# A change to a kernel

A Trainium2 kernel in raw Bass. Each change is traced through the code before it is run; then its result is given, and at the end why.

## The inputs

From the reference program:

~~~python
kernel_name = 'mk_adaln_ffn_d1_seqx_r4_7f282e'
_drawn_inputs = setup_inputs
def setup_inputs(seed: int=0):
    np.random.seed(seed)
    _w = jnp.asarray
    def _rec_inputs():
        import jax
        import jax.numpy as jnp
        _rk = jax.random.key(seed)
        x = -7.109e-05 + 0.9999 * jax.random.normal(jax.random.fold_in(_rk, 1), (32, 64, 1024), jnp.float32)
        _lenS = 64 - jax.random.randint(jax.random.fold_in(_rk, 7), (32,), 0, max(1, 64 // 4) + 1, jnp.int32)
        _lenS2 = 64 - jax.random.randint(jax.random.fold_in(_rk, 8), (32,), 0, max(1, 64 // 4) + 1, jnp.int32)
        itok_B_0_15 = jax.random.randint(jax.random.fold_in(_rk, 11), (32,), 0, 16, jnp.int32)
        return (x, itok_B_0_15)
    x, itok_B_0_15 = _rec_inputs()
    def _L0_cond_setup():
        import jax, jax.numpy as jnp
        import numpy as np
        B, C, T = (64, 64, 1024)
        S, D = (16, 64)
        key = jax.random.key(seed)
        k1, k2, k3 = jax.random.split(key, 3)
        x = jax.random.normal(k1, (B, C, T), dtype=jnp.float32)
        condition = jax.random.randint(k2, (B,), 0, S, dtype=jnp.int64)
        bound = float(np.sqrt(6.0 / C))
        weights = jax.random.uniform(k3, (S, C, D), dtype=jnp.float32, minval=-bound, maxval=bound)
        return {'x': x, 'condition': condition, 'weights': weights}
    _L0_cond_all = _L0_cond_setup()
    _L0_cond_in = {k: v for k, v in _L0_cond_all.items() if k in ('weights',)}
    del _L0_cond_all
    def _L0_ffn_setup():
        import jax, jax.numpy as jnp
        import numpy as np
        B, S, D, F = (4, 512, 1024, 4096)
        key = jax.random.key(seed)
        k = jax.random.split(key, 5)
        scale_in = 1.0 / np.sqrt(D)
        scale_out = 1.0 / np.sqrt(F)
        return {'input': jax.random.normal(k[0], (B, S, D), dtype=jnp.float32), 'inter_w': jax.random.normal(k[1], (D, F), dtype=jnp.float32) * scale_in, 'inter_b': jax.random.normal(k[2], (F,), dtype=jnp.float32) * 0.02, 'output_w': jax.random.normal(k[3], (F, D), dtype=jnp.float32) * scale_out, 'output_b': jax.random.normal(k[4], (D,), dtype=jnp.float32) * 0.02}
    _L0_ffn_all = _L0_ffn_setup()
    _L0_ffn_in = {k: v for k, v in _L0_ffn_all.items() if k in ('inter_w', 'inter_b', 'output_w', 'output_b')}
    del _L0_ffn_all
    return {'x': x, 'itok_B_0_15': itok_B_0_15, 'L0_cond_weights': _L0_cond_in['weights'], 'L0_ffn_inter_w': _L0_ffn_in['inter_w'], 'L0_ffn_inter_b': _L0_ffn_in['inter_b'], 'L0_ffn_output_w': _L0_ffn_in['output_w'], 'L0_ffn_output_b': _L0_ffn_in['output_b']}
def setup_inputs(seed=0):
    import zlib
    import numpy as np
    out = dict(_drawn_inputs(seed))
    spreads = {}
    factors = {'L0_ffn_inter_b': 5.585, 'L0_ffn_output_b': 3.976}
    for name, (base, spread) in spreads.items():
        noise = np.random.default_rng([zlib.crc32(name.encode()), seed]).standard_normal(out[name].shape)
        drawn = base * np.exp(spread * noise) if base else spread * noise
        out[name] = jnp.asarray(drawn.astype(out[name].dtype))
    for name, factor in factors.items():
        out[name] = (out[name] * factor).astype(out[name].dtype)
    return out
~~~

## The kernel

This version passes the check below. Parts that the changes do not touch are left out, as marked.

~~~python
from contextlib import ExitStack
import concourse.bass as bass
from concourse import mybir
F32 = mybir.dt.float32
F32R = mybir.dt.float32r
I32 = mybir.dt.int32
ALU = mybir.AluOpType
ACT = mybir.ActivationFunctionType
P = 128
BANK = 512
KIB = 1024
BASE = 1152
PRODUCTS = 7
FRESH = (0, 1, 5)
ROLE = (0, 1, 0, 1, 0, 1, 0)
RANK = 26
TARGETS = ((("10", 1),), (("01", 1),), (("30", -1),), (("00", 1), ("30", 1)), (("00", -1),),
           (("31", 1),), (("30", 1), ("31", 1)), (("21", -1),), (("01", -1),), (("31", -1),),
           (("20", -1), ("30", -1), ("31", -1)), (("30", -1),), (("10", 1), ("31", 1)), (), (("00", -1),), (("20", -1),),
           (("00", 1), ("01", 1), ("10", -1), ("11", -1)), (("01", -1), ("11", 1)), (("10", 1), ("11", 1)), (("21", 1),),
           (("20", 1),), (("00", -1), ("30", -1)), (("11", -1), ("21", 1)), (("11", -1), ("21", 1)), (("10", -1),),
           (("21", -1),))
FRESH2 = (0, 1, 6, 7, 8, 10, 17, 18, 19, 20, 21, 25)
P_PART = (0, 1, 15, 16, 4, None, 3, None, 5, None, 6, 7, None, None, 8, 6, 9, 10, 11, 12, None, 2, 13, 12, 14, 13)
Q_PART = (None, None, None, None, None, 0, None, 1, None, 2, 3, 4, 3, 5, None, 6, None, 3, 7, 8, 7, None, 7, None, None, 9)
P_PARTS, Q_PARTS = 17, 10
SUM_0 = (15, 16, 4)
SUM_2 = (3,)
BUFFER = (0, 1, 0, 0, 3, 0, 2, 0, 1, 2, 0, 6, 5, 2, 1, 4, 3, 0, 2, 5, 0, 3, 0, 2, 1, 0)
MIX = {2: 0, 3: 1, 6: 2, 5: 3, 7: 4, 9: 5, 10: 6, 11: 7, 13: 8, 17: 9, 14: 10, 18: 11, 20: 12, 21: 13, 22: 14, 23: 15, 24: 16, 25: 17}
B2_LATER = {"10": 12, "01": 8}
def adds(t):
    return 2 * sum(len(TARGETS[u]) for u in range(t + 1))
def build(nc, x, itok, cond_w, w1, b1, w2, b2, out):
    B, C, D = x.shape
    SETS = cond_w.shape[0]
    F = w1.shape[1]
    PER = P // C
    PASSES = 2
    TILES = B // PER // PASSES
    KB = D // P
    KH = KB // 2
    GROUP = 512
    NG = F // GROUP
    GROUPS = PASSES * NG
    CHUNKS = 2 * PRODUCTS
    S1STEPS = GROUPS * CHUNKS
    KS = NG
    RING = 3
    WARM = 11
    HRING = 5
    PAIRS = RANK * KS // 2
    TB = 4
    NPART = 10
    assert (PER, TILES, KB, NG, PASSES) == (2, 8, 8, 8, 2)
    x_tok = x.rearrange("(h j s) c t -> h (s c) j t", h=PASSES, s=PER)
    out_tok = out.rearrange("(h j s) c t -> h (s c) j t", h=PASSES, s=PER)
    cond_sets = cond_w.rearrange("s c d -> c s d")
    w1_v = w1.rearrange("(k p) f -> p k f", p=P)
    w2_v = w2.rearrange("(g r p) d -> r p g d", r=4, p=P)
    p_mem = nc.dram_tensor("p_mem", [P_PARTS, NG // 2, P, 2, BANK], F32, kind="Internal").ap()
    q_mem = nc.dram_tensor("q_mem", [Q_PARTS, NG // 2, P, 2, BANK], F32, kind="Internal").ap()
    y_raw_mem = nc.dram_tensor("y_raw_mem", [KH, P, 4, BANK], F32, kind="Internal").ap()
    y_mem = nc.dram_tensor("y_mem", [PRODUCTS, P, 2, KH, BANK], F32, kind="Internal").ap()
    with ExitStack() as ctx:
        def at(name, kib, shape, dt=F32):
            return nc.alloc_sbuf_tensor_at(name, [P, *shape], dt, offset=BASE + int(kib * KIB))
        def sem(name):
            return ctx.enter_context(nc.semaphore(name))
        w2_buf = [at(f"w2_buf{i}", k, [KS, BANK]) for i, k in enumerate((0, 16, 32, 48, 96, 128, 200))]
        OUT = {b: at(f"out{b}", k, [TB, BANK]) for b, k in
               (("10", 64), ("01", 72), ("30", 80), ("00", 88), ("31", 144), ("21", 152), ("20", 184), ("11", 192))}
        y = [at(f"y{i}", 16 * i, [2, KH, BANK], F32R) for i in range(PRODUCTS)]
        y_whole = {i: at(f"y_whole{i}", 16 * i + 8, [KH, BANK]) for i in (2, 3, 4, 5, 6)}
        b11 = t1_y = y_whole[2]
        b22 = y_whole[3]
# ... lines 77 to 79 left out
        w1_raw = [at("w1_raw0", 128, [KB, GROUP]), at("w1_raw1", 112, [KB, GROUP])]
        c11, c12, c22, c21 = (at(n, 144 + 4 * i, [2, BANK]) for i, n in enumerate(("c11", "c12", "c22", "c21")))
        g11, g12, g22, g21 = (at(n, 184 + 4 * i, [2, BANK]) for i, n in enumerate(("g11", "g12", "g22", "g21")))
        x1 = [at(f"x1_{j}", k, [D]) for j, k in enumerate((112, 116, 120, 124, 156, 216, 200, 184))]
        lhs = [at(f"lhs{i}", 160 + 4 * i, [2, BANK], F32R) for i in range(RING)]
        rhs = [at(f"rhs{i}", 172 + 4 * i, [2, BANK], F32R) for i in range(RING)]
        s4_w, s1_w, s2_w = (at(n, 172 + 4 * i, [KH, 2 * P]) for i, n in enumerate(("s4_w", "s1_w", "s2_w")))
        x0 = at("x0", 172, [TILES, D])
        y1_stage = [at(f"y1_stage{i}", 188 + 4 * i, [KB, P]) for i in range(2)]
        h_raw = [at(f"h_raw{i}", k, [2, BANK]) for i, k in enumerate((112, 116, 120, 124, 216))]
        part = [at(f"part{i}", 200 + 2 * i, [BANK]) for i in range(NPART)]
        part_second = {8: at("part8_second", 156, [BANK]), 9: at("part9_second", 158, [BANK])}
        y1_in = at("y1_in", 184, [4, BANK])
        y1_out = [at(f"y1_out{i}", 192 + 4 * i, [2, BANK], F32R) for i in range(2)]
        cond_all = at("cond_all", 204, [SETS, C])[0:C]
        wdiag = at("wdiag", 208, [PASSES * TILES, P])
# ... lines 96 to 100 left out
        ps = ctx.enter_context(nc.psum_tensor("ps", [P, 8, BANK], F32))
# ... lines 102 to 106 left out
        x1_in = [sem(f"x1_in{j}") for j in range(TILES)]
        x_in = {b: sem(f"x_in{b}") for b in OUT}
        b2_in = {b: sem(f"b2_in{b}") for b in OUT}
        w1_in = [[sem(f"w1_in{i}{k}") for k in range(2)] for i in range(2)]
        w2_in = [sem(f"w2_in{i}") for i in range(6)]
# ... lines 112 to 121 left out
        summed_0, summed_2 = sem("summed_0"), sem("summed_2")
        out_done, out_ended = sem("out_done"), sem("out_ended")
        ones_made = sem("ones_made")
        wdiag_zero = sem("wdiag_zero")
# ... lines 126 to 131 left out
        tile_done = sem("tile_done")
# ... lines 133 to 151 left out
        mixed = sem("mixed")
        acc_added = sem("acc_added")
        y1_t = sem("y1_t")
        y1_split = sem("y1_split")
        block = ctx.enter_context(nc.Block())
        def by_runs(columns):
            return columns.rearrange("p (b a) -> p a b", a=2)
        def runs(kept):
            return kept.rearrange("p (a b) -> p a b", a=2)
        def by_pairs(kept):
            return kept.rearrange("p (a b) -> p b a", a=2)
        def blk(b):
            return slice(b * P, (b + 1) * P)
        def step1(n, c):
            return n * CHUNKS + c
        def step2(t, q=0):
            return S1STEPS + t * KS + q
        def rhs_n(t, q=0):
            return t * KS + q
        def columns_of(n):
            return n if n < NG else 2 * NG - 1 - n
        def raw_of(n):
            return columns_of(n) % 2
        def w1_loads(n, k):
            if n <= NG:
                return min(n, NG - 1) // 2 + 1
            return NG // 2 + (n - NG + 1) // 2 - (k if n % 2 else 0)
        def sums_up_to(n):
            return n + 1 if n < NG else n
        def bank1(n, role, p):
            return 4 * (n % 2) + 2 * role + p
        def bank2(t, tb):
            return 4 * (t % 2) + tb
        def w1_part(n, c):
            i, p = divmod(c, 2)
            raw = w1_raw[raw_of(n)]
            lo, hi = slice(p * P, (p + 1) * P), slice((2 + p) * P, (3 + p) * P)
            return (raw[:, 0:KH, lo], s1_w[:, :, lo], s2_w[:, :, lo], s4_w[:, :, lo],
                    raw[:, 0:KH, hi], raw[:, KH:KB, lo], raw[:, KH:KB, hi])[i]
        def split1(s, part):
            return lhs[s % RING][:, part, :].rearrange("p (k f) -> p k f", k=KH)
        def w2_part(t, q):
            return w2_buf[BUFFER[t]][:, q, :]
        def h_part(t, q):
            return h_raw[(t * KS + q) // 2 % HRING][:, q % 2, :]
        def summed(n):
            return P_PART[2 * n // KS] is not None and Q_PART[2 * n // KS] is not None
        def sums(n):
            return sum(summed(i) for i in range(n % HRING, n + 1, HRING))
        def sum_tiles(n):
            return (c11, c12) if n % 2 == 0 else (c12, c11)
        def blocks(n):
            return (*sum_tiles(n), c22, c21) if n < NG - 1 else (g11, g12, g22, g21)
        def part_of(k, n):
            return part_second[k] if n >= NG and k in part_second else part[k]
        def kept(k, n):
            first, second = {4: (32, 16), 7: (16, 0), 8: (32, 0)}.get(k, (16, 16))
            return first * min(n, NG) + second * max(n - NG, 0)
        def wait_kept(engine, k, n):
            if n > NG and k == 8:
                engine.wait_ge(summed_0, 16 * len(SUM_0) * (n - NG))
            elif n > NG and k == 7:
                engine.wait_ge(summed_2, 16 * len(SUM_2) * (n - NG))
            elif n > 0:
                engine.wait_ge(part_kept[k], kept(k, n))
        def y1_item(n, c):
            slot = 6 * (n - 1) + c // 2 - 1
            kb, i = divmod(slot, PRODUCTS + 2)
            return kb * PRODUCTS + i - 2 if 0 < n < NG - 1 and c in range(2, CHUNKS, 2) and i >= 2 else None
        ALL_ACT, ALL_DVE = 10, 6
        BEHIND = (1, 1, 3, 3, 5, 5, 7, 9)
        def which(engine, i):
            return engine.value_load(itok_sb[0:1, i:i + 1], min_val=0, max_val=SETS - 1)
        def pick(i, number):
            j, s = divmod(i, PER)
            rows = slice(s * C, (s + 1) * C)
            return wdiag[rows, j:j + 1, rows], cond_all[:, bass.ds(number, 1), :]
        def out_of(dram, b):
            i, n = int(b[0]), int(b[1])
            return dram[i // 2, :, TB * (i % 2):TB * (i % 2 + 1), n * BANK:(n + 1) * BANK]
        ENDS = (slice(0, BANK // 2), slice(BANK // 2, BANK))
        LAST = RANK - 1
        ADDED = adds(LAST - 1)
        @block.sync
        def _(sp):
            def load_w1(n):
                i, g = raw_of(n), columns_of(n)
                if n == NG + 1:
                    sp.wait_ge(lhs_lo, step1(NG - 2, CHUNKS))
                    cols = slice(2 * P, GROUP)
                    sp.dma_start(w1_raw[i][:, 0:KH, cols],
                                 w1_v[:, 0:KH, g * GROUP + cols.start:g * GROUP + cols.stop]).then_inc(w1_in[i][0], 16)
                    return
                if n >= 2:
                    sp.wait_ge(lhs_lo, step1(n - 2, CHUNKS))
                for k in range(2):
                    cols = slice(0, GROUP)
                    if n == 0 and k == 0:
                        sp.dma_start(w1_raw[0][:, 0:KH, 0:2 * P], w1_v[:, 0:KH, 0:2 * P]).then_inc(a11_in, 16)
                        cols = slice(2 * P, GROUP)
                    sp.dma_start(w1_raw[i][:, k * KH:(k + 1) * KH, cols],
                                 w1_v[:, k * KH:(k + 1) * KH, g * GROUP + cols.start:g * GROUP + cols.stop]).then_inc(w1_in[i][k], 16)
            def keep(mem, i, n, tile, done):
                g = columns_of(n)
                sp.dma_start(mem[i, g // 2, :, g % 2, :], tile).then_inc(done, 16)
            def keep_part(mem, i, n, k):
                sp.wait_ge(part_made[k], n + 1)
                keep(mem, i, n, part_of(k, n)[:], part_kept[k])
            def keep_first(n, c):
                h11, h12, h22, h21 = blocks(n)
                if c == 0:
                    sp.wait_ge(c12_gelu, 2 * n + 2)
                    keep(p_mem, 13, n, h12[:, 1, :], c12_kept)
                    sp.wait_ge(c22_gelu, 2 * n + 2)
                    keep(p_mem, 14, n, h22[:, 1, :], c22_kept)
                if c == 1:
# ... lines 268 to 307 left out
            def keep_y1(item):
                kb, i = divmod(item, PRODUCTS)
                sp.wait_ge(y1_split, item + 1)
                sp.dma_start(y_mem[i][:, :, kb, :], y1_out[item % 2][:].bitcast(F32)).then_inc(y1_kept[item % 2], 16)
                if i == PRODUCTS - 1 and kb + 1 < KH:
                    sp.dma_start(y1_in[:], y_raw_mem[kb + 1]).then_inc(y1_back, 16)
            def load_y(i):
                if i == 0:
                    for k in range(2):
                        sp.wait_ge(y1_kept[k], 16 * KH * PRODUCTS // 2)
                sp.wait_ge(step_done, step1(NG - 1, 2 * i + 2))
                sp.dma_start(y[i][:].bitcast(F32), y_mem[i]).then_inc(y_in[i], 16)
            def load_h(n):
                t, u = divmod(n, KS // 2)
                if n >= HRING:
                    sp.wait_ge(lhs_lo, step2(0, 2 * (n - HRING) + 2))
                mem, i = (p_mem, P_PART[t]) if P_PART[t] is not None else (q_mem, Q_PART[t])
                sp.dma_start(h_raw[n % HRING][:], mem[i, u]).then_inc(h_in[n % HRING], 16)
            def load_w2(z, b):
                r, n = int(b[0]), int(b[1])
                sp.dma_start(w2_buf[z][:], w2_v[r][:, :, n * BANK:(n + 1) * BANK]).then_inc(w2_in[z], 16)
            def load_x(b):
                sp.dma_start(OUT[b][:], out_of(x_tok, b)).then_inc(x_in[b], 16)
            def store(b):
                sp.dma_start(out_of(out_tok, b), OUT[b][:]).then_inc(out_done, 16)
            sp.dma_start(cond_all[:, 0:SETS // 2], cond_sets[:, 0:SETS // 2]).then_inc(cond_in, 16)
            for j in range(2):
                sp.dma_start(x0[:, j, 0:BANK], x_tok[0, :, j, 0:BANK]).then_inc(x0_half[j], 16)
                sp.dma_start(x0[:, j, BANK:D], x_tok[0, :, j, BANK:D]).then_inc(x0_in[j], 16)
            for j in range(2, TILES):
                sp.dma_start(x0[:, j, :], x_tok[0, :, j, :]).then_inc(x0_in[j], 16)
# ... lines 339 to 343 left out
            for j in range(TILES):
                sp.wait_ge(y1_taken, 2 * (j + 1))
                n, cols = j // TB, blk(j % TB)
                for k in range(2):
                    sp.dma_start(y_raw_mem[:, :, 2 * k + n, cols].rearrange("k p t -> p k t"),
                                 y1_stage[j % 2][:, k * KH:(k + 1) * KH, :]).then_inc(y1_staged[j % 2], 16)
                if j == TB:
                    load_w1(1)
            for n in range(GROUPS):
                for c in range(CHUNKS):
# ... lines 354 to 364 left out
                    if (n, c) == (1, 2):
                        for i in range(2):
                            sp.wait_ge(y1_staged[i], 32 * TB)
                        sp.dma_start(y1_in[:], y_raw_mem[0]).then_inc(y1_back, 16)
                    if y1_item(n, c) is not None:
# ... lines 370 to 389 left out
            for n in range(HRING, PAIRS):
# ... lines 391 to 443 left out
                if n == 52:
                    load_x("11")
                if n == 60:
                    sp.wait_ge(acc_added, adds(12))
                    store("31")
                if n == 73:
                    sp.wait_ge(rhs_lo, rhs_n(16, KS))
                    sp.wait_ge(mixed, 4 * (MIX[18] + 1))
                    load_w2(3, "11")
                if n == 77:
                    sp.wait_ge(rhs_lo, rhs_n(17, KS))
                    load_w2(0, "10")
                if n == 80:
                    sp.wait_ge(acc_added, adds(17))
                    store("01")
                if n == 86:
                    sp.wait_ge(mixed, 4 * (MIX[20] + 1))
                    load_w2(4, "30")
                if n == 91:
                    sp.wait_ge(acc_added, adds(20))
                    store("20")
                if n == 96:
                    sp.wait_ge(acc_added, adds(21))
                    store("00")
                    store("30")
                load_h(n)
            sp.wait_ge(acc_added, adds(23))
            store("11")
            sp.wait_ge(acc_added, adds(24))
            store("10")
            for tb in range(TB):
                sp.wait_ge(acc_added, ADDED + 2 + tb)
                cols = slice(0, BANK) if tb < TB - 1 else ENDS[0]
                sp.dma_start(out_of(out_tok, "21")[:, tb, cols], OUT["21"][:, tb, cols]).then_inc(out_done, 16)
            sp.wait_ge(out_done, 16 * (7 + TB))
            sp.wait_ge(out_ended, 16)
        @block.gpsimd
        def _(pool):
            nc.gpsimd.memset(wdiag[0:C, :, C:P], 0.0).then_inc(wdiag_zero, 1)
            nc.gpsimd.memset(wdiag[C:P, :, 0:C], 0.0).then_inc(wdiag_zero, 1)
            pool.wait_ge(itok_in, 16)
            number = which(pool, 0)
            pool.wait_ge(cond_in, 32)
            for i in range(0, TILES * PER, 3):
                to, of = pick(i, which(pool, i) if i > 0 else number)
                nc.gpsimd.tensor_copy(to, of).then_inc(picked[0], 1)
            pool.wait_ge(picked[0], 6)
            def picks1(first_j, end_j):
                for i in range((TILES + first_j) * PER, (TILES + end_j) * PER):
                    to, of = pick(i, which(pool, i))
                    nc.gpsimd.tensor_copy(to, of).then_inc(picked1, 1)
                pool.wait_ge(picked1, end_j * PER)
            def sum_part(i, n, k, done):
                g = columns_of(n)
                pool.dma_start(p_mem[i, g // 2, :, g % 2, :], part_of(k, n)[:], accum_op=ALU.add).then_inc(done, 16)
            def sum_0(n):
                if n == NG:
                    for k in (4, 6, 8):
                        wait_kept(pool, k, NG)
                pool.wait_ge(part_made[8], n + 1)
                for i in SUM_0:
                    sum_part(i, n, 8, summed_0)
            def sum_2(n):
                pool.wait_ge(part_made[7], n + 1)
                for i in SUM_2:
                    sum_part(i, n, 7, summed_2)
            picks1(0, TILES)
            for n in range(NG, GROUPS):
                sum_0(n)
                sum_2(n)
            def add_b2(b):
                cols = slice(int(b[1]) * BANK, (int(b[1]) + 1) * BANK)
                if b in B2_LATER:
                    pool.wait_ge(acc_added, adds({"10": 0, "01": 1}[b]))
                else:
                    pool.wait_ge(x_in[b], 16)
                for tb in range(TB):
                    pool.dma_start(OUT[b][:, tb, :], b2[cols].partition_broadcast(P), accum_op=ALU.add).then_inc(b2_in[b], 16)
            def add_second(n):
                t, u = divmod(n, KS // 2)
                pool.wait_ge(h_in[n % HRING], 16 * (n // HRING + 1))
                pool.dma_start(h_raw[n % HRING][:], q_mem[Q_PART[t], u], accum_op=ALU.add).then_inc(h_sum[n % HRING], 16)
            for b in ("30", "00", "31", "01", "21", "20", "10"):
                add_b2(b)
            for k in range(NPART):
                wait_kept(pool, k, GROUPS)
            pool.wait_ge(g11_kept, 16 * NG)
            for n in range(PAIRS):
                if n == 60:
                    add_b2("11")
                if summed(n):
                    add_second(n)
        @block.tensor
        def _(pe):
            def cond(n):
                for j in range(n * TB, (n + 1) * TB):
                    pe.wait_ge(x0_half[j] if j < 2 else x0_in[j], 16)
                    for e in range(3):
                        pe.wait_ge(picked[e], len(range(e, PER * (j + 1), 3)))
                    for kb in range(KB):
                        if j < 2 and kb == KH:
                            pe.wait_ge(x0_in[j], 16)
                        if j == TB:
                            pe.wait_ge(kept_dve if kb % 2 else kept_act, kb // 2 + 1)
                        last = nc.tensor.matmul(ps[:, kb, blk(j - n * TB)], x0[:, j, blk(kb)], wdiag[:, j, :],
                                                start=True, stop=True)
                        if j == n * TB + TB - 1:
                            last.then_inc(cond_done, 1)
            def cond1(j):
# ... lines 553 to 559 left out
                for kb in range(KB):
                    last = nc.tensor.matmul(ps[:, 4 + 2 * (j % 2) + kb // KH, blk(kb % KH)], x1[j][:, blk(kb)],
                                            wdiag[:, TILES + j, :], start=True, stop=True)
                    if kb % KH == KH - 1:
                        last.then_inc(cond1_done, 1)
            def first(n, c):
                i, p = divmod(c, 2)
                s = step1(n, c)
                bank = bank1(n, ROLE[i], p)
                if i == 0 and n >= 2:
                    pe.wait_ge(c21_gelu, 2 * (n - 2) + p + 1)
# ... lines 571 to 589 left out
                    pe.wait_ge(y_in[i], 16)
                pe.wait_ge(lhs_lo, s + 1)
                hi, lo = split1(s, 0), split1(s, 1)
                for k in range(KH):
                    if (n, p) == (0, 0) and k % 2 == 0:
                        pe.wait_ge(y_split, 2 * i + k // 2 + 1)
                    for u, (w, part) in enumerate(((hi, 0), (hi, 1), (lo, 0))):
                        last = nc.tensor.matmul(ps[:, bank, :], w[:, k, :], by_pairs(y[i][:, part, k, :]),
                                                start=(i in FRESH and k == 0 and u == 0),
                                                stop=(k == KH - 1 and u == 2), skip_group_check=True)
                last.then_inc(step_done, 1)
            def second(t, q):
                s, r = step2(t, q), rhs_n(t, q) % RING
                pe.wait_ge(lhs_lo, s + 1)
                pe.wait_ge(rhs_lo, rhs_n(t, q) + 1)
                for tb in range(TB):
                    if q == 0 and t >= 2 and tb % 2 == 0:
                        pe.wait_ge(acc_added, adds(t - 3) + (tb // 2 + 1) * len(TARGETS[t - 2]))
                    if q == 0 and t < 2 and tb == 0:
                        pe.wait_ge(c21_gelu, 2 * (GROUPS - 1 + t))
                        pe.wait_ge(c11_added, 2 * (GROUPS - 1 + t))
                    for u, (a, w) in enumerate(((0, 0), (0, 1), (1, 0))):
                        last = nc.tensor.matmul(ps[:, bank2(t, tb), :], lhs[s % RING][:, a, blk(tb)], by_pairs(rhs[r][:, w, :]),
                                                start=(t in FRESH2 and q == 0 and u == 0),
                                                stop=(q == KS - 1 and u == 2), skip_group_check=True)
                last.then_inc(step_done, 1)
            def last_two():
                t, q = LAST, KS - 2
                s, r = step2(t, q), rhs_n(t, q)
                pe.wait_ge(lhs_lo, s + 2)
                pe.wait_ge(rhs_lo, r + 2)
                for tb in range(TB):
                    if tb == TB - 1:
                        pe.wait_ge(acc_added, ADDED + 1)
                    for e, cols in enumerate(ENDS if tb == TB - 1 else (slice(0, BANK),)):
                        bank = bank2(t - e, tb)
                        for i in range(2):
                            for u, (a, w) in enumerate(((0, 0), (0, 1), (1, 0))):
                                last = nc.tensor.matmul(ps[:, bank, cols], lhs[(s + i) % RING][:, a, blk(tb)],
                                                        by_pairs(rhs[(r + i) % RING][:, w, :])[:, cols.start // 2:cols.stop // 2, :],
                                                        start=(e == 1 and i == 0 and u == 0),
                                                        stop=(i == 1 and u == 2), skip_group_check=True)
                        last.then_inc(tile_done, 1)
            pe.wait_ge(ones_made, 1)
            for i in range(WARM):
                nc.tensor.matmul(ps[:, i % 2, 0:P], ones[:, 0:P], ones[:, P:2 * P], start=True, stop=True)
            pe.wait_ge(wdiag_zero, 2)
            for n in range(2):
                cond(n)
            for n in range(GROUPS):
                for c in range(CHUNKS):
                    first(n, c)
                    if n == 0:
                        for j in range(TILES):
                            if BEHIND[j] == c:
                                cond1(j)
            for t in range(RANK):
                for q in range(KS if t < LAST else KS - 2):
                    second(t, q)
            last_two()
        @block.scalar
        def _(act):
            def y_keep(n):
                for kb in ((0, 2, 4, 6), (0, 2, 4, 5, 6, 7))[n]:
                    act.wait_ge(cond_done, n * KB + kb + 1)
                    to = ((b11, b12), (b21, b22))[kb // KH][n]
                    nc.scalar.activation(runs(to[:, kb % KH, :]), by_runs(ps[:, kb, :]), ACT.Copy).then_inc(kept_act, 1)
            def y1_take(j):
                for k in range(2):
                    act.wait_ge(cond1_done, 2 * j + k + 1)
                    if j >= 2 and k == 0:
                        act.wait_ge(y1_staged[j % 2], 32 * (j // 2))
                    nc.scalar.activation(y1_stage[j % 2][:, k * KH:(k + 1) * KH, :].rearrange("p k t -> p (k t)"),
                                         ps[:, 4 + 2 * (j % 2) + k, :], ACT.Copy).then_inc(y1_taken, 1)
            def y_high(i):
                for u in range(2):
                    if i in (0, 3, 5):
                        act.wait_ge(kept_act, {0: u + 1, 3: ALL_ACT, 5: ALL_ACT}[i])
                        act.wait_ge(kept_dve, {0: u + 1, 3: ALL_DVE, 5: ALL_DVE}[i])
                    else:
                        act.wait_ge(y_t, 2 * (0, 1, 2, 0, 3, 0, 4)[i] + u - 1)
                    whole = (b11, t1_y, t2_y, b22, t3_y, b21, t4_y)[i]
                    half = slice(2 * u, 2 * u + 2)
                    nc.scalar.activation(y[i][:, 0, half, :], whole[:, half, :], ACT.Copy).then_inc(y_hi, 1)
            def high1(n, c):
                i, p = divmod(c, 2)
                s = step1(n, c)
                if s >= RING:
                    act.wait_ge(step_done, s - RING + 1)
                if i == 0 and n == 0:
                    act.wait_ge(a11_in, 16)
                elif i in (0, 5, 6):
                    act.wait_ge(w1_in[raw_of(n)][i != 0], 16 * w1_loads(n, int(i != 0)))
                else:
                    act.wait_ge(s_made[(None, 0, 1, 3, 2)[i]], sums_up_to(n))
                nc.scalar.activation(split1(s, 0), w1_part(n, c), ACT.Copy).then_inc(lhs_hi, 1)
            def copy1(n, c, p, to, copied):
                act.wait_ge(step_done, step1(n, c) + 1)
                nc.scalar.activation(to[:, p, :], ps[:, bank1(n, ROLE[c // 2], p), :], ACT.Copy).then_inc(copied, 1)
            def gelu(n, m, p, to, of, made):
                col = 4 * columns_of(n) + 2 * m + p
                nc.scalar.activation(to[:, p, :], of, ACT.Gelu_apprx_tanh, bias=b1_col[:, col:col + 1]).then_inc(made, 1)
            def gelu_c11(n, p):
                act.wait_ge(c11_added, 2 * n + p + 1)
                if n >= NG:
                    act.wait_ge(part_made[7], n)
                    act.wait_ge(c11_kept, 32 * NG)
                if n > NG:
                    act.wait_ge(g11_kept, 16 * (n - NG))
                gelu(n, 0, p, blocks(n)[0], sum_tiles(n)[0][:, p, :], c11_gelu)
            def gelu_c21(n, p):
                act.wait_ge(step_done, step1(n, 12 + p) + 1)
                if 0 < n and p == 0:
                    act.wait_ge(part_made[7], n)
                    act.wait_ge(c21_kept, 16 * min(n, NG))
                gelu(n, 1, p, blocks(n)[3], ps[:, bank1(n, 0, p), :], c21_gelu)
            def negate(n, k, of, of_made):
                act.wait_ge(of_made, 2 * n + 2 if k == 8 or n >= NG else 2 * n + 1)
                wait_kept(act, k, n)
                if n == NG:
                    act.wait_ge(c21_kept, 16 * NG)
                nc.scalar.activation(part_of(k, n)[:], of, ACT.Copy, scale=-1.0).then_inc(part_made[k], 1)
            def trail(n, c):
                if c == 0:
                    gelu_c11(n, 0)
                    if n >= NG:
                        negate(n, 9, g22[:, 0, :], c22_gelu)
                if c == 1:
                    gelu_c11(n, 1)
                    gelu_c21(n, 0)
                    if n < NG:
                        negate(n, 8, blocks(n)[0][:, 1, :], c11_gelu)
                if c == 2:
                    gelu_c21(n, 1)
                    if n < NG:
                        negate(n, 9, blocks(n)[3][:, 0, :], c21_gelu)
# ... lines 726 to 766 left out
            def high2(t, q):
                s, r, n = step2(t, q), rhs_n(t, q) % RING, rhs_n(t, q) // 2
                act.wait_ge(step_done, s - RING + 1)
                act.wait_ge(h_in[n % HRING], 16 * (n // HRING + 1))
                if summed(n):
                    act.wait_ge(h_sum[n % HRING], 16 * sums(n))
                nc.scalar.activation(lhs[s % RING][:, 0, :], h_part(t, q), ACT.Copy).then_inc(lhs_hi, 1)
                if t in MIX:
                    act.wait_ge(mixed, 4 * MIX[t] + q // 2 + 1)
                elif q == 0:
                    act.wait_ge(w2_in[BUFFER[t]], {0: 16, 1: 16, 4: 16, 8: 32, 12: 16, 15: 32, 16: 32, 19: 16}[t])
                nc.scalar.activation(runs(rhs[r][:, 0, :]), by_runs(w2_part(t, q)), ACT.Copy).then_inc(rhs_hi, 1)
            def y1_high(kb, i):
                item = kb * PRODUCTS + i
                if i == 0:
                    act.wait_ge(y1_back, 16 * (kb + 1))
                if i in (1, 2, 4, 6):
                    act.wait_ge(y1_t, 4 * kb + {1: 1, 2: 2, 4: 3, 6: 4}[i])
                if item >= 2:
                    act.wait_ge(y1_kept[item % 2], 16 * (item // 2))
                nc.scalar.activation(runs(y1_out[item % 2][:, 0, :]), by_runs(y1_in[:, (0, 0, 0, 3, 1, 2, 2)[i], :]), ACT.Copy).then_inc(y1_hi, 1)
# ... lines 788 to 792 left out
            act.wait_ge(itok_in, 16)
            number = which(act, 1)
            act.wait_ge(cond_in, 32)
            for i in range(1, TILES * PER, 3):
                to, of = pick(i, which(act, i) if i > 1 else number)
                nc.scalar.activation(to, of, ACT.Copy).then_inc(picked[1], 1)
            y_keep(0)
            y_high(0)
            high1(0, 0)
            high1(0, 1)
            y_keep(1)
            y_high(1)
            for n in range(GROUPS):
                for c in range(CHUNKS):
                    if n > 0 or c >= 2:
                        high1(n, c)
                    if (n, c) == (0, 3):
                        y1_take(0)
                        y1_take(1)
                    if n == 0 and c in (3, 5, 7, 8, 10):
                        y_high({3: 2, 5: 3, 7: 4, 8: 5, 10: 6}[c])
                    if n == 0:
                        for j in range(2, TILES):
                            if BEHIND[j] + 3 == c:
                                y1_take(j)
                    if n > 0:
                        trail(n - 1, c)
                    within(n, c)
                    if y1_item(n, c) is not None:
                        y1_high(*divmod(y1_item(n, c), PRODUCTS))
            for t in range(RANK):
                for q in range(KS):
                    high2(t, q)
                    if t == 0:
                        trail(GROUPS - 1, q)
            act.wait_ge(acc_added, ADDED + TB + 2)
            act.dma_start(out_of(out_tok, "21")[:, TB - 1, ENDS[1]], OUT["21"][:, TB - 1, ENDS[1]]).then_inc(out_ended, 16)
        @block.vector
        def _(dve):
            def y_keep(n):
                for kb in ((1, 3, 5, 7), (1, 3))[n]:
                    dve.wait_ge(cond_done, n * KB + kb + 1)
                    to = ((b11, b12), (b21, b22))[kb // KH][n]
                    nc.vector.tensor_copy(runs(to[:, kb % KH, :]), by_runs(ps[:, kb, :])).then_inc(kept_dve, 1)
            def y_low(i):
                whole = (b11, t1_y, t2_y, b22, t3_y, b21, t4_y)[i]
                for u in range(2):
                    dve.wait_ge(y_hi, 2 * i + u + 1)
                    half = slice(2 * u, 2 * u + 2)
                    nc.vector.tensor_tensor(y[i][:, 1, half, :], whole[:, half, :], y[i][:, 0, half, :].bitcast(F32),
                                            ALU.subtract).then_inc(y_split, 1)
            def t1_sum(u):
                dve.wait_ge(kept_act, KH + 1 + u)
                dve.wait_ge(kept_dve, KH + 1 + u)
                half = slice(2 * u, 2 * u + 2)
                nc.vector.tensor_tensor(t1_y[:, half], b12[:, half], b11[:, half], ALU.subtract).then_inc(y_t, 1)
            def y_sum(to, a, b):
                for u in range(2):
                    half = slice(2 * u, 2 * u + 2)
                    nc.vector.tensor_tensor(to[:, half], a[:, half], b[:, half], ALU.subtract).then_inc(y_t, 1)
            def low1(n, c):
                s = step1(n, c)
                dve.wait_ge(lhs_hi, s + 1)
                nc.vector.tensor_tensor(split1(s, 1), w1_part(n, c), split1(s, 0).bitcast(F32),
                                        ALU.subtract).then_inc(lhs_lo, 1)
            def sum_w1(n, k):
                raw = w1_raw[raw_of(n)]
                a11, a12 = raw[:, 0:KH, 0:2 * P], raw[:, KH:KB, 0:2 * P]
                a21, a22 = raw[:, 0:KH, 2 * P:4 * P], raw[:, KH:KB, 2 * P:4 * P]
                if n > 0 and k in (1, 2, 4):
                    dve.wait_ge(lhs_lo, step1(n - 1, {1: 4, 2: 6, 4: 8}[k]))
                if k == 1:
# ... lines 865 to 867 left out
                    for half in range(2):
                        dve.wait_ge(w1_in[raw_of(n)][half], 16 * w1_loads(n, half))
                    nc.vector.tensor_tensor(s1_w[:], a21, a22, ALU.add).then_inc(s_made[0], 1)
                if k == 2:
                    dve.wait_ge(s_made[0], sums_up_to(n))
                    nc.vector.tensor_tensor(s2_w[:], s1_w[:], a11, ALU.subtract).then_inc(s_made[1], 1)
                if k == 4:
                    dve.wait_ge(s_made[1], sums_up_to(n))
                    nc.vector.tensor_tensor(s4_w[:], a12, s2_w[:], ALU.subtract).then_inc(s_made[3], 1)
                if k == 3:
                    dve.wait_ge(s_made[0], sums_up_to(n))
                    nc.vector.tensor_tensor(a21, a11, a21, ALU.subtract).then_inc(s_made[2], 1)
            def sums_within(n, c):
                if n == 0 and c in (2, 4, 6):
                    sum_w1(0, {2: 2, 4: 4, 6: 3}[c])
                if n == 0 and c in (12, 13):
                    sum_w1(1, c - 11)
                if n == 1 and c in (1, 4):
                    sum_w1(1, {1: 4, 4: 3}[c])
                if 0 < n < GROUPS - 1 and n != NG - 1 and c in (6, 7, 8, 10):
                    sum_w1(n + 1, {6: 1, 7: 2, 8: 4, 10: 3}[c])
            def add1(n, c, p, tile, added):
                dve.wait_ge(step_done, step1(n, c) + 1)
                bank = bank1(n, ROLE[c // 2], p)
                nc.vector.tensor_tensor(tile[:, p, :], ps[:, bank, :], tile[:, p, :], ALU.add).then_inc(added, 1)
            def add_c11(n, p):
                dve.wait_ge(s1_copied, 2 * n + p + 1)
                add1(n, 10 + p, p, sum_tiles(n)[0], c11_added)
            def begin(k, n, a, b, op):
                wait_kept(dve, k, n)
                nc.vector.tensor_tensor(part_of(k, n)[:], a, b, op).then_inc(part_begun, 1)
            def combine(k, n, a, b, op):
                wait_kept(dve, k, n)
                nc.vector.tensor_tensor(part_of(k, n)[:], a, b, op).then_inc(part_made[k], 1)
            def trail_first(n, c):
                q11, q12, q22, q21 = blocks(n)
# ... lines 904 to 960 left out
            def within(n, c):
                if c in (9, 10):
                    p = c - 9
                    dve.wait_ge(s2_copied, 2 * n + p + 1)
                    add1(n, 6 + p, p, sum_tiles(n)[1], c12_added)
                if c in (11, 12):
                    p = c - 11
                    dve.wait_ge(p5_copied, 2 * n + p + 1)
                    add1(n, 8 + p, p, c22, c22_added)
                if c == 13:
                    add_c11(n, 0)
            def low2(t, q):
                s, r = step2(t, q), rhs_n(t, q) % RING
                dve.wait_ge(lhs_hi, s + 1)
                nc.vector.tensor_tensor(lhs[s % RING][:, 1, :], h_part(t, q), lhs[s % RING][:, 0, :].bitcast(F32),
                                        ALU.subtract).then_inc(lhs_lo, 1)
                dve.wait_ge(rhs_hi, rhs_n(t, q) + 1)
                nc.vector.tensor_tensor(runs(rhs[r][:, 1, :]), by_runs(w2_part(t, q)), runs(rhs[r][:, 0, :]).bitcast(F32),
                                        ALU.subtract).then_inc(rhs_lo, 1)
            def add2(t, i):
# ... lines 981 to 986 left out
                elif t == B2_LATER.get(b) or fresh:
                    dve.wait_ge(b2_in[b], 16 * TB)
                to, of = OUT[b][:, 2 * u:2 * u + 2, :], ps[:, bank2(t, 2 * u):bank2(t, 2 * u) + 2, :]
                if sign > 0:
                    nc.vector.tensor_tensor(to, of, to, ALU.add).then_inc(acc_added, 1)
                else:
                    nc.vector.tensor_tensor(to, to, of, ALU.subtract).then_inc(acc_added, 1)
            def mix(t, u, to, a, b, op):
                pair = slice(2 * u, 2 * u + 2)
                dve.wait_ge(mixed, 4 * MIX[t] + u)
                nc.vector.tensor_tensor(w2_buf[to][:, pair], w2_buf[a][:, pair], w2_buf[b][:, pair], op).then_inc(mixed, 1)
            def mix_w2(w, u):
                if w == 0:
# ... lines 1000 to 1043 left out
            def beside(w, i):
                if w > 0 and i < 2 * len(TARGETS[w - 1]):
                    add2(w - 1, i)
                if (w, i) in ((11, 6), (11, 7), (12, 2), (12, 3)):
                    mix(13, (w - 11) * 2 + i % 2, 2, 2, 0, ALU.add)
                if i >= 4:
                    mix_w2(w, i - 4)
            def y1_sum(kb, n):
                to, a, b = ((0, 1, 0), (0, 3, 0), (1, 3, 1), (2, 2, 0))[n]
                if n == 0:
                    dve.wait_ge(y1_back, 16 * (kb + 1))
                if n in (1, 3):
                    dve.wait_ge(y1_t, 4 * kb + (1 if n == 1 else 3))
                if n in (0, 1, 3):
                    dve.wait_ge(y1_split, kb * PRODUCTS + (1, 2, 0, 6)[n])
                nc.vector.tensor_tensor(y1_in[:, to, :], y1_in[:, a, :], y1_in[:, b, :], ALU.subtract).then_inc(y1_t, 1)
            def y1_low(kb, i):
                item = kb * PRODUCTS + i
                dve.wait_ge(y1_hi, item + 1)
                o = y1_out[item % 2]
                nc.vector.tensor_tensor(runs(o[:, 1, :]), by_runs(y1_in[:, (0, 0, 0, 3, 1, 2, 2)[i], :]), runs(o[:, 0, :]).bitcast(F32),
                                        ALU.subtract).then_inc(y1_split, 1)
            nc.vector.memset(ones[:], 1.0).then_inc(ones_made, 1)
            dve.wait_ge(itok_in, 16)
            number = which(dve, 2)
            dve.wait_ge(cond_in, 32)
            for i in range(2, TILES * PER, 3):
                to, of = pick(i, which(dve, i) if i > 2 else number)
                nc.vector.tensor_copy(to, of).then_inc(picked[2], 1)
            dve.wait_ge(b1_in, 16)
            for k in range(P // 32):
                rows = slice(32 * k, 32 * (k + 1))
                nc.vector.transpose(b1_col[rows, :], b1_rows[0:F // P, rows]).then_inc(b1_ready, 1)
            y_keep(0)
            y_low(0)
# ... lines 1079 to 1089 left out
                    sums_within(n, c)
                    if n == 0:
                        if c == 3:
                            dve.wait_ge(kept_act, ALL_ACT)
                            dve.wait_ge(y_t, 2)
                            y_sum(t2_y, b22, t1_y)
                            y_low(2)
                        if c == 5:
                            y_sum(t3_y, b22, b12)
                            y_low(3)
                        if c == 7:
                            y_low(4)
                            y_sum(t4_y, b21, t2_y)
                        if c in (9, 11):
                            y_low({9: 5, 11: 6}[c])
                    if 0 < n <= NG:
                        trail_first(n - 1, c)
                    elif n > NG:
                        trail_second(n - 1, c)
                    within(n, c)
                    if y1_item(n, c + 1) is not None:
                        kb, i = divmod(y1_item(n, c + 1), PRODUCTS)
                        if i in (1, 2, 4, 6):
                            y1_sum(kb, {1: 0, 2: 1, 4: 2, 6: 3}[i])
                    if y1_item(n, c) is not None:
                        y1_low(*divmod(y1_item(n, c), PRODUCTS))
            for t in range(RANK):
                for q in range(KS):
                    low2(t, q)
                    if t == 0:
                        trail_second(GROUPS - 1, q)
                    if t > 0 or q >= 2:
                        beside(*divmod(rhs_n(t, q) - 2, KS))
            last_block = OUT["21"]
            dve.wait_ge(step_done, step2(LAST, KS - 2))
            nc.vector.tensor_tensor(last_block[:, TB - 1, ENDS[1]], last_block[:, TB - 1, ENDS[1]],
                                    ps[:, bank2(LAST, TB - 1), ENDS[1]], ALU.subtract).then_inc(acc_added, 1)
            for tb in range(TB - 1):
                dve.wait_ge(tile_done, tb + 1)
                nc.vector.tensor_tensor(last_block[:, tb, :], last_block[:, tb, :], ps[:, bank2(LAST, tb), :],
                                        ALU.subtract).then_inc(acc_added, 1)
            for e, cols in enumerate(ENDS):
                dve.wait_ge(tile_done, TB + e)
                nc.vector.tensor_tensor(last_block[:, TB - 1, cols], last_block[:, TB - 1, cols],
                                        ps[:, bank2(LAST - e, TB - 1), cols], ALU.subtract).then_inc(acc_added, 1)
_INS = ["x", "itok_B_0_15", "L0_cond_weights", "L0_ffn_inter_w", "L0_ffn_inter_b", "L0_ffn_output_w", "L0_ffn_output_b"]
def kernel(**inputs):
    import numpy as _np
    import concourse.bacc as _bacc
    from concourse import mybir as _mybir
    from concourse.bass_utils import run_bass_kernel_spmd as _run
    nc = _bacc.Bacc("TRN2", target_bir_lowering=False, num_devices=1, dynamic_dma_scratch_size=1024)
    arrays, args = {}, []
    for name in _INS:
        a = _np.ascontiguousarray(inputs[name])
        arrays[f"in_{name}_dram"] = a
        args.append(nc.dram_tensor(f"in_{name}_dram", a.shape, _mybir.dt.from_np(a.dtype), kind="ExternalInput").ap())
    out = nc.dram_tensor("out_dram", arrays["in_x_dram"].shape, F32, kind="ExternalOutput").ap()
    build(nc, *args, out)
    r = _run(nc, [arrays], core_ids=[0])
    return r.results[0]["out_dram"]
~~~

## The check

Each version is built for the chip and then run in the instruction-level simulator with its race detector on. The run must end, and the outputs must be finite and agree with the reference within bounds. A version can fail by a data race, a semaphore race, a deadlock, NaN or inf, wrong values, a read of memory that it has not written, or a refusal by the build. The simulator fills memory that was never written with NaN and refuses most reads of bytes that still belong to an earlier tile. The race detector takes semaphore waits and drains, with what follows from them, as order. Queue order serves between TensorE's matmuls and transposes, except in the row-tile case below; on another engine it does not order a compute instruction's write after an earlier compute instruction's read, whatever the distance. It also counts as data races, when nothing orders them, two engines on one PSUM bank and 32-partition quadrant, reads included; two matmuls from different row tiles of one tiling mode into one bank and quadrant; and two Pool instructions in which different Q7 cores both read or both write the same 16 partitions, the cores being counted from each operand's start partition. A wait on an engine's compute instruction covers its earlier compute instructions. Most reads of SBUF or PSUM bytes last written under another tensor's name are refused, padding included.

## Change 1, to the kernel above

~~~diff
--- before.py
+++ after.py
@@ -229,7 +229,8 @@
         def out_of(dram, b):
             i, n = int(b[0]), int(b[1])
             return dram[i // 2, :, TB * (i % 2):TB * (i % 2 + 1), n * BANK:(n + 1) * BANK]
-        ENDS = (slice(0, BANK // 2), slice(BANK // 2, BANK))
+        ENDS = (slice(0, BANK // 2), slice(BANK // 2, 3 * BANK // 4), slice(3 * BANK // 4, BANK))
+        SECOND = slice(BANK // 2, BANK)
         LAST = RANK - 1
         ADDED = adds(LAST - 1)
         @block.sync
@@ -476,7 +477,7 @@
                 cols = slice(0, BANK) if tb < TB - 1 else ENDS[0]
                 sp.dma_start(out_of(out_tok, "21")[:, tb, cols], OUT["21"][:, tb, cols]).then_inc(out_done, 16)
             sp.wait_ge(out_done, 16 * (7 + TB))
-            sp.wait_ge(out_ended, 16)
+            sp.wait_ge(out_ended, 32)
         @block.gpsimd
         def _(pool):
             nc.gpsimd.memset(wdiag[0:C, :, C:P], 0.0).then_inc(wdiag_zero, 1)
@@ -622,12 +623,12 @@
                     if tb == TB - 1:
                         pe.wait_ge(acc_added, ADDED + 1)
                     for e, cols in enumerate(ENDS if tb == TB - 1 else (slice(0, BANK),)):
-                        bank = bank2(t - e, tb)
+                        bank = bank2(t - min(e, 1), tb)
                         for i in range(2):
                             for u, (a, w) in enumerate(((0, 0), (0, 1), (1, 0))):
                                 last = nc.tensor.matmul(ps[:, bank, cols], lhs[(s + i) % RING][:, a, blk(tb)],
                                                         by_pairs(rhs[(r + i) % RING][:, w, :])[:, cols.start // 2:cols.stop // 2, :],
-                                                        start=(e == 1 and i == 0 and u == 0),
+                                                        start=(e > 0 and i == 0 and u == 0),
                                                         stop=(i == 1 and u == 2), skip_group_check=True)
                         last.then_inc(tile_done, 1)
             pe.wait_ge(ones_made, 1)
@@ -825,8 +826,9 @@
                     high2(t, q)
                     if t == 0:
                         trail(GROUPS - 1, q)
-            act.wait_ge(acc_added, ADDED + TB + 2)
-            act.dma_start(out_of(out_tok, "21")[:, TB - 1, ENDS[1]], OUT["21"][:, TB - 1, ENDS[1]]).then_inc(out_ended, 16)
+            for e in (1, 2):
+                act.wait_ge(acc_added, ADDED + TB + 1 + e)
+                act.dma_start(out_of(out_tok, "21")[:, TB - 1, ENDS[e]], OUT["21"][:, TB - 1, ENDS[e]]).then_inc(out_ended, 16)
         @block.vector
         def _(dve):
             def y_keep(n):
@@ -1122,8 +1124,8 @@
                         beside(*divmod(rhs_n(t, q) - 2, KS))
             last_block = OUT["21"]
             dve.wait_ge(step_done, step2(LAST, KS - 2))
-            nc.vector.tensor_tensor(last_block[:, TB - 1, ENDS[1]], last_block[:, TB - 1, ENDS[1]],
-                                    ps[:, bank2(LAST, TB - 1), ENDS[1]], ALU.subtract).then_inc(acc_added, 1)
+            nc.vector.tensor_tensor(last_block[:, TB - 1, SECOND], last_block[:, TB - 1, SECOND],
+                                    ps[:, bank2(LAST, TB - 1), SECOND], ALU.subtract).then_inc(acc_added, 1)
             for tb in range(TB - 1):
                 dve.wait_ge(tile_done, tb + 1)
                 nc.vector.tensor_tensor(last_block[:, tb, :], last_block[:, tb, :], ps[:, bank2(LAST, tb), :],
@@ -1131,7 +1133,7 @@
             for e, cols in enumerate(ENDS):
                 dve.wait_ge(tile_done, TB + e)
                 nc.vector.tensor_tensor(last_block[:, TB - 1, cols], last_block[:, TB - 1, cols],
-                                        ps[:, bank2(LAST - e, TB - 1), cols], ALU.subtract).then_inc(acc_added, 1)
+                                        ps[:, bank2(LAST - min(e, 1), TB - 1), cols], ALU.subtract).then_inc(acc_added, 1)
 _INS = ["x", "itok_B_0_15", "L0_cond_weights", "L0_ffn_inter_w", "L0_ffn_inter_b", "L0_ffn_output_w", "L0_ffn_output_b"]
 def kernel(**inputs):
     import numpy as _np
~~~

### Trace

1. The hunks in order.
 - `ENDS` goes from two slices to three: columns 0:256, 256:384 and 384:512. A new name `SECOND` is 256:512.
 - On SP the closing wait on `out_ended` goes from 16 to 32.
 - In `last_two` the bank becomes `bank2(t - min(e, 1), tb)`, and `start` holds for `e > 0`. With three slices there is one more matmul group and one more `tile_done` increment.
 - On ACT one closing store becomes two, waiting for `acc_added` at `ADDED + TB + 1 + e` with e = 1, 2. Each increments `out_ended`.
 - On DVE the early subtract takes `SECOND` where it took the old `ENDS[1]`.
 - In the last DVE loop the bank is `bank2(LAST - min(e, 1), TB - 1)`, and the loop makes three trips.

2. Constants. `S1STEPS` = 16·14 = 224. `LAST` = 25, so `step2(25, 6)` = 224 + 206 = 430. The target counts for t = 0..24 sum to 37, so `ADDED` = `adds(24)` = 74. `bank2(25, tb)` = 4 + tb and `bank2(24, tb)` = tb.

3. The early subtract. `SECOND` equals the old `ENDS[1]`, columns 256:512, so this instruction keeps its operands: `OUT["21"]` row 3 and bank 7. It runs after `step_done` reaches 430, when all steps before q = 6 of t = 25 have landed in bank 7. It raises `acc_added` to 75. Who else touches bank 7 then? PE writes banks 4, 5 and 6 for tb = 0..2 and stops at `pe.wait_ge(acc_added, ADDED + 1)` before tb = 3. That wait closes the question.

4. The matmuls of `last_two` by hand. s = 430 gives lhs slots 1 and 2, and rhs index 206 gives slots 2 and 0; both steps were awaited through `lhs_lo` 432 and `rhs_lo` 208.
 - tb = 0, 1, 2: banks 4, 5, 6, full width, `tile_done` 1, 2, 3.
 - tb = 3, e = 0: bank 7, columns 0:256, six matmuls, no start, `tile_done` 4.
 - tb = 3, e = 1: bank 3, columns 256:384, moving pairs 128:192, start on the first matmul, `tile_done` 5.
 - tb = 3, e = 2: bank 3, columns 384:512, moving pairs 192:256, start on its first matmul, `tile_done` 6.
 The moving slice has 64 pairs of 2, which is 128 columns, equal to the output. The shapes are legal and stay within one bank.

5. Does the second `start` in bank 3 destroy the e = 1 sums? The Trainium skill (PSUM — Partial Sum Buffer) says that such a matmul clears the written-bits over the whole 2 KiB bank in its quadrants, but not the data. The e = 1 group is complete by then and TensorE matmuls finish in program order, so its 128 columns keep their numbers. For e = 2 the start overwrites columns 384:512, then five matmuls add. The values in bank 3 come out right if nothing interferes.

6. Is bank 3 free before e = 1 begins? Its earlier user is t = 24, whose adds end at `acc_added` 74. PE has waited for 75, which includes all of those. Writing bank 3 at e = 1 is therefore ordered after the last earlier read.

7. DVE's closing reads. After the early subtract come tb = 0..2, reading banks 4, 5, 6 at `tile_done` 1, 2, 3 and raising `acc_added` to 76, 77, 78. The last loop:
 - e = 0 waits for `tile_done` 4, reads bank 7 columns 0:256, raises to 79.
 - e = 1 waits for `tile_done` 5, reads bank 3 columns 256:384, raises to 80.
 - e = 2 waits for `tile_done` 6, reads bank 3 columns 384:512, raises to 81.

8. What does PE do while DVE makes the e = 0 read? It writes bank 3, and DVE reads bank 7. Different banks, no conflict. This is why the previous code put its second half into `bank2(LAST - 1, 3)`.

9. What does PE do while DVE makes the e = 1 read? That read begins once `tile_done` reaches 5, raised by the last e = 1 matmul. PE's next instructions are the six e = 2 matmuls into `ps[:, 3, 384:512]`. Between `last.then_inc(tile_done, 1)` of e = 1 and the first of these no wait stands: the only wait in the tb = 3 body is `pe.wait_ge(acc_added, ADDED + 1)`, passed before e = 0. On the other side DVE waits for 5, not 6. Hence the PE writes of e = 2 and the DVE read of e = 1 are unordered in both directions.

10. Do the disjoint columns save it? The same skill page states that TensorE writes and VectorE reads of one bank and 32-partition quadrant collide even at disjoint columns. Both accesses here cover all 128 partitions, so they share all four quadrants of bank 3. The check counts this as a data race whatever the actual timing.

11. The remaining places. In `OUT["21"]` row 3, the `SECOND` write and the later subtracts of e = 1 and e = 2 overlap on DVE: PE waited for `acc_added` 75 before the matmuls that raise `tile_done` to 5 and 6, so DVE's wait carries completion of the earlier write. ACT's stores wait for 80 and 81, which match the producing subtracts. SP's store of columns 0:256 waits for `ADDED + 2 + 3` = 79, matching e = 0. `out_ended` receives 16 + 16 = 32, as the wait asks, and two increments summed to a full total leave no ambiguity. No cycle arises, since PE does not wait on the closing subtracts.

12. `add2` is partly left out, but its drains enter here only through the `acc_added` count, and the finding does not rest on it.

13. Weighing. The counts, shapes, values and stores hold. One fault stands: splitting the second half into two groups in the same bank 3 lets DVE read the first quarter while PE writes the second, with no wait between them. It is present on every schedule, as an absence of order. The forecast is a data race on PSUM bank 3 between the e = 2 matmuls and the e = 1 subtract.

Verdict before the run: it fails with a data race (chance of passing: 4 in 100).

### Result

The version failed with a data race.

~~~text
PsumBankConflict: PSUM bank conflict (core 0): DVE READ(ps) and the earlier PE WRITE(ps) both use PSUM bank 3, partitions 0-31, and nothing orders them: the earlier instruction is PE instruction #5335 and engine DVE is only synchronized with PE instructions through #5329.
Prior Instruction I-7886 :  PE Matmult out=[dt.float32@ps_set+1920:[[4096, 128], [1, 128]]] in=[dt.float32r@rhs0_97_set+192:[[1024, 128], [1, 64], [256, 2]], dt.float32r@lhs2_96_set+896:[[1024, 128], [1, 128]]] start_tensor_calc=False stop_tensor_calc=True tile_size=(128, 128) tile_position=(0, 0)  update:S[tile_done]++1
Current Instruction I-13404 : DVE TensorTensor wait:S[tile_done]>=5 out=[dt.float32@out21_61_set+1792:[[2048, 128], [1, 128]]] in=[dt.float32@out21_61_set+1792:[[2048, 128], [1, 128]], dt.float32@ps_set+1792:[[4096, 128], [1, 128]]] op=AluOpType.subtract  update:S[acc_added]++1
~~~

## Trying a fix

Step 9 found this fault: PE #5335 is the last e = 2 matmul, and `tile_done` >= 5 covers PE only through #5329, the last e = 1 matmul. Both touch bank 3. The third piece needs its own drained bank, in the matmul and the subtract alike; bank 2 serves.

~~~diff
--- before.py
+++ after.py
@@ -624,5 +624,5 @@
                         pe.wait_ge(acc_added, ADDED + 1)
                     for e, cols in enumerate(ENDS if tb == TB - 1 else (slice(0, BANK),)):
-                        bank = bank2(t - min(e, 1), tb)
+                        bank = bank2(t - min(e, 1), tb - e // 2)
                         for i in range(2):
                             for u, (a, w) in enumerate(((0, 0), (0, 1), (1, 0))):
@@ -1134,5 +1134,5 @@
                 dve.wait_ge(tile_done, TB + e)
                 nc.vector.tensor_tensor(last_block[:, TB - 1, cols], last_block[:, TB - 1, cols],
-                                        ps[:, bank2(LAST - min(e, 1), TB - 1), cols], ALU.subtract).then_inc(acc_added, 1)
+                                        ps[:, bank2(LAST - min(e, 1), TB - 1 - e // 2), cols], ALU.subtract).then_inc(acc_added, 1)
 _INS = ["x", "itok_B_0_15", "L0_cond_weights", "L0_ffn_inter_w", "L0_ffn_inter_b", "L0_ffn_output_w", "L0_ffn_output_b"]
 def kernel(**inputs):
~~~

The pieces now use banks 7, 3 and 2, so each closing read of DVE is apart from the later PE writes. Bank 2 was last read for t = 24, by `acc_added` 74, and PE waits for 75. `start` on the first e = 2 matmul clears it. Counts and shapes stay. The remaining risk is a mismatch hidden in the closing stores on `out_ended`; their counts of 80, 81 and 32 fit. Chance of passing: 95 in 100.

The patched version passed the check.

The run confirms that bank 2 for e = 2, in both the matmul and the subtract, removes the conflict, and that the three pieces agree with the reference; the patched version was not run on a chip. This cures the fault and keeps all three pieces and their stores, at the price of one more bank, already drained. "clears it" in the forecast holds for the written-bits of bank 2, not its data. The printed lines show no other place to mend.

## Why change 1 failed

The deciding rule, in the check's terms and in the Trainium skill (PSUM — Partial Sum Buffer), is that two engines on one bank and quadrant with nothing to order them conflict, even at disjoint columns. Before the change, e = 1 was PE's last group, so nothing wrote bank 3 during its read. On a chip, accesses that overlap raise `PSUM_COLLISION` and can return wrong data; overlap is likely, not run.

The trace in hindsight. The forecast was right, and by the true cause. Steps 9 and 10 decided it, and both hold. The recount agrees: 37 targets, `ADDED` 74, step 430, lhs slots 1 and 2, rhs slots 2 and 0, and `acc_added` 75 to 81. The pass of the patched version, which altered only the choice of bank, is consistent with `out_ended` 32 and the ACT waits, in the simulator. It does not test the second start in bank 3 of step 5, since e = 2 there starts in bank 2; that step rests on the skill page. Step 12 rightly set `add2` aside.

To carry over. When a matmul group is split so that its drain can begin earlier, check that no later matmul writes a bank and quadrant being drained with nothing to order the two; disjoint columns of one bank and quadrant still conflict.
